# A change to a kernel

A Trainium2 kernel in raw Bass. Each change is traced through the code before it is run; then its result is given, and at the end why.

## The inputs

From the reference program:

~~~python
kernel_name = 'mk_conv_seq_d2_conv_nchw1024_r4_e644af'
~~~

The reference program's inputs, by name, type and shape:

~~~text
x: float32 [4, 256, 16, 16]
L0_conv_w1: float32 [64, 256, 1, 1]
L0_conv_gn1_scale: float32 [64]
L0_conv_gn1_bias: float32 [64]
L0_conv_w_off: float32 [27, 64, 3, 3]
L0_conv_b_off: float32 [27]
L0_conv_w2: float32 [64, 64, 3, 3]
L0_conv_gn2_scale: float32 [64]
L0_conv_gn2_bias: float32 [64]
L0_conv_w3: float32 [256, 64, 1, 1]
L0_conv_gn3_scale: float32 [256]
L0_conv_gn3_bias: float32 [256]
L1_conv_w1: float32 [64, 256, 1, 1]
L1_conv_peg_w: float32 [64, 1, 3, 3]
L1_conv_peg_b: float32 [64]
L1_conv_w2: float32 [64, 64, 3, 3]
L1_conv_w3: float32 [256, 64, 1, 1]
L1_conv_bn1_g: float32 [64]
L1_conv_bn1_b: float32 [64]
L1_conv_bn1_m: float32 [64]
L1_conv_bn1_v: float32 [64]
L1_conv_bn2_g: float32 [64]
L1_conv_bn2_b: float32 [64]
L1_conv_bn2_m: float32 [64]
L1_conv_bn2_v: float32 [64]
L1_conv_bn3_g: float32 [256]
L1_conv_bn3_b: float32 [256]
L1_conv_bn3_m: float32 [256]
L1_conv_bn3_v: float32 [256]
~~~

## The kernel

This version passes the check below. Parts that the changes do not touch are left out, as marked.

~~~python
from contextlib import ExitStack
import concourse.bass as bass
from concourse import mybir
P = 128
B, C, H, W = 4, 256, 16, 16
HALVES = 2
B2 = B // HALVES
N = H * W
CB = 64
TAPS = 9
OFF = 3 * TAPS
OFF_ROWS = 32
CH = C // P
PIX = B2 * N
NQ = N // P
T = B2 * NQ
ROWS_Q = H // NQ
PER_SLOT = 3
SLOT_OF = (1, 2, 0)
TURNS = TAPS // PER_SLOT
TAPS_A = 5
BANK = 512
V_MAIN = BANK // CB
UNITS = T * HALVES
ROOT_AT, NORMALISE_AT = 20, 22
WHOLE = UNITS - HALVES
THIRDS = tuple((i, j) for i in range(WHOLE) for j in range(TURNS)) + tuple(
    (WHOLE + h, j) for j in range(TURNS) for h in range(HALVES))
def third_after(t, k):
    return THIRDS.index((HALVES * t + 1, k // PER_SLOT)) + 1
def products_before(i, j):
    return i + 1 if i < WHOLE else WHOLE + HALVES * j + i - WHOLE + 1
HP, WP = H + 2, W + 2
EPS = 1e-5
QMAX = float(2 ** 15 - 1)
LEAST_MAX = 1e-12
ROUND = 1.5 * 2.0 ** 23
LAST_WHOLE = (1, 1)
SQRT2 = 1.4142135623730951
LEAST_POWER = 2.0 ** -14
# ... lines 41 to 45 left out
ALU = mybir.AluOpType
ACT = mybir.ActivationFunctionType
AX_X = mybir.AxisListType.X
(V_GN1S, V_GN1B, V_GN2S, V_GN2B, V_GN3S, V_GN3B, V_PEGB, V_BOFF, V_BNG, V_BNB, V_BNM, V_BNV) = (
    0, 1, 2, 3, 4, 8, 12, 13, 14, 18, 22, 26)
V_COLS = 30
Q_W1, Q_PEG, Q_W2, Q_W3 = 0, CH * CB, CH * CB + TAPS, CH * CB + TAPS + TAPS * CB
Q_COLS = Q_W3 + C
C_FOLD, C_COORD, C_ID, C_AVG8, C_DEV8 = 0, CB, CB + H, CB + H + P, CB + H + 2 * P
C_COLS = C_DEV8 + P
PIECES = ((0, 0, 0, 2), (1, 0, 0, 2), (0, 1, 0, 2), (1, 1, 0, 2))
IDLE = (7, 2, 3, 4, 8, 5, 1, 7, 7, 5, 0, 6, 0, 6, 0, 2, 0, 3)
def build(nc, x, first, pairs, consts, woff, grid, w2, w3, wq, out):
    with ExitStack() as ctx:
        def sb(name, shape, dt=F32):
            return ctx.enter_context(nc.sbuf_tensor(name, shape, dt))
        def ps(name, shape):
            return ctx.enter_context(nc.psum_tensor(name, shape, F32))
        def sem(name):
            return ctx.enter_context(nc.semaphore(name))
# ... lines 66 to 72 left out
        ident = consts_sb[:, C_ID:C_ID + P]
        avg8 = consts_sb[:, C_AVG8:C_AVG8 + P]
        dev8 = consts_sb[:, C_DEV8:C_DEV8 + P]
        fold = consts_sb[:, C_FOLD:C_FOLD + CB]
        coord = consts_sb[:, C_COORD:C_COORD + H]
# ... lines 78 to 89 left out
        feat_flat = sb("feat_flat", [P, PIX])
        om_sb = sb("om_sb", [P, PIX])
        omt_sb = sb("omt_sb", [P, B2, NQ, HALVES, OFF_ROWS])
        mask = sb("mask", [P, B2, NQ, HALVES, TAPS])
        hats = sb("hats", [P, T, HALVES, 2, TAPS, H])
        g_rows = [sb(f"g_rows{i}", [P, TAPS, H, W]) for i in range(3)]
        g_cols = [[sb(f"g_cols{t}{h}", [P, TAPS * NQ, P]) for h in range(HALVES)] for t in range(T)]
        v_sb = sb("v_sb", [P, B, NQ, TAPS, CB])
        feat2 = sb("feat2", [P, B2, N])
        spent = [g_cols[0][h][:].rearrange("p k n -> p (k n)") for h in range(HALVES)]
        SIZE = CH * PIX * HALVES
        def pieces(t):
            return t.rearrange("p (c b h n) -> p c b h n", c=CH, b=B2, h=HALVES)
        y0 = pieces(spent[0][:, 0:SIZE])
        act = sb("act", [P, B2, N])
        quot, res = (pieces(g_cols[1][h][:].rearrange("p k n -> p (k n)")[:, 0:SIZE]) for h in range(HALVES))
        pads = [sb(f"pad{i}", [P, B2, HALVES, HP, WP], BF16) for i in range(2)]
        raw = sb("raw", [P, B2, N])
        zeros = sb("zeros", [P, BANK], BF16)
        zero_sb = sb("zero_sb", [P, 1])
        one_sb = sb("one_sb", [P, 1])
        minus_round = sb("minus_round", [P, 1])
        eps_sb = sb("eps_sb", [P, 1])
        stats = sb("stats", [P, B2, 4, 6])
        mv = sb("mv", [P, B2, 4, 2])
        var = sb("var", [P, B2, 4])
        dev_sb = sb("dev_sb", [P, B2, 4])
        std = sb("std", [P, B2, 4])
        rstd = sb("rstd", [P, B2, 4])
        gn_scale = sb("gn_scale", [P, B2, 4])
        mean_gamma = sb("mean_gamma", [P, B2, 4])
        gn_bias = sb("gn_bias", [P, B2, 4])
        bn_std = sb("bn_std", [P, 4])
        bn_inv = sb("bn_inv", [P, 4])
        bn_off = sb("bn_off", [P, 4])
        piece_max = sb("piece_max", [P, B2, 4])
        mx = sb("mx", [P, 5, B2])
        unused = sb("unused", [P, B2 * P])
        least_scale = sb("least_scale", [P, 1])
        first_max = sb("first_max", [P, 5])
        first_scale = sb("first_scale", [P, 5])
        q_inv = sb("q_inv", [P, 5])
        q_scale = sb("q_scale", [P, 5])
        q_floor = sb("q_floor", [P, 1])
        bn_minus = sb("bn_minus", [P, 2])
        bn_mul = sb("bn_mul", [P, 4])
        slot = [ps(f"slot{i}", [P, 2 * BANK]) for i in range(3)]
        both_acc = ps("acc", [P, B2 * BANK])
        acc = [both_acc[:, BANK * b2:BANK * b2 + BANK] for b2 in range(B2)]
        small = [slot[2][:, BANK * b2:BANK * b2 + BANK] for b2 in range(B2)]
        first_in, pairs_in, consts_in, woff_in, grid_in, w2_in, w3_in, wq_in, stored = (
            sem(n) for n in ("first_in", "pairs_in", "consts_in", "woff_in", "grid_in", "w2_in", "w3_in", "wq_in", "stored"))
# ... lines 142 to 147 left out
        mv_ready = sem("mv_ready")
        sums_done = sem("sums_done")
        sq_ready = sem("sq_ready")
        sq_done = sem("sq_done")
        var_ready = sem("var_ready")
        std_ready = sem("std_ready")
        gn_ready = sem("gn_ready")
        feat_ready = sem("feat_ready")
# ... lines 156 to 180 left out
        max_ready = sem("max_ready")
        max_spread = sem("max_spread")
        relu_ready = sem("relu_ready")
        quot_ready = sem("quot_ready")
# ... lines 185 to 191 left out
        sum_ready = sem("sum_ready")
        half_ready = sem("half_ready")
        res_ready = sem("res_ready")
        chain = sem("dve_chain")
        block = ctx.enter_context(nc.Block())
        def window(tile, b2, k):
            dy, dx = k // 3, k % 3
            return tile[:, b2, dy:dy + H, dx:dx + W]
        def inner(tile, b2):
            return tile[:, b2, 1:1 + H, 1:1 + W]
        def image(t):
            return t.rearrange("p (y x) -> p y x", y=H)
        def conv3_out(c, h, b2):
            if b2 == 1 and c == 0:
                return acc[h][:, 0:N]
            bank = c * (1 - b2)
            return slot[h][:, BANK * bank:BANK * bank + N]
        def vars_of(b2):
            return acc[0][:, 0:4] if b2 == 0 else slot[1][:, BANK:BANK + 4]
        def sums_of(n, b2):
            return acc[0][:, N:N + 8] if n == 3 else small[b2][:, 0:8]
        SPREADS = (0, 1, 3, 4, 5)
        def spread_of(n, b2):
            return small[b2][:, P:2 * P]
        def last_out(c, b2):
            return ((slot[0], slot[1]), (both_acc, slot[2]))[b2][c][:].rearrange("p (h n) -> p h n", h=HALVES)[:, :, 0:N]
        def rows(h):
            return slice(CB * h, CB * h + CB)
        def flat(t):
            return t.rearrange("p h n -> p (h n)")
        x_v = x.rearrange("(h b) (c p) n -> b c p h n", h=HALVES, c=CH)
        out_v = out.rearrange("(h b) (c p) n -> b c p h n", h=HALVES, c=CH)
        @block.sync
        def _(sp):
            sp.dma_start(first_sb[:], first).then_inc(first_in, 16)
            sp.dma_start(x_sb[:, 1, 0], x_v[0, 1]).then_inc(x_in[0][1], 16)
            sp.dma_start(pairs_sb[:], pairs).then_inc(pairs_in, 16)
            for c in range(CH):
                sp.dma_start(x_sb[:, c, 1], x_v[1, c]).then_inc(x_in[1][c], 16)
            sp.dma_start(woff_sb[:], woff).then_inc(woff_in, 16)
            sp.dma_start(grid_sb[:], grid).then_inc(grid_in, 16)
            sp.dma_start(consts_sb[:], consts).then_inc(consts_in, 16)
            sp.dma_start(w2_sb[:], w2).then_inc(w2_in, 16)
            sp.dma_start(wq_sb[:], wq).then_inc(wq_in, 16)
            sp.dma_start(w3_sb[:], w3).then_inc(w3_in, 16)
            for i, (c, b2, h, n) in enumerate(PIECES):
                sp.wait_ge(res_ready, i + 1)
                if i == len(PIECES) - 1:
                    sp.wait_ge(half_ready, 1)
                sp.dma_start(out_v[b2, c, :, h:h + n], res[:, c, b2, h:h + n]).then_inc(stored, 16)
            sp.wait_ge(stored, 16 * len(PIECES))
        @block.gpsimd
        def _(pool):
            nc.gpsimd.memset(feat[:], 0.0).then_inc(pads_zero, 1)
            for t in pads:
                nc.gpsimd.memset(t[:], 0.0).then_inc(pads_zero, 1)
            for b2 in range(B2):
                pool.wait_ge(feat_ready, b2 + 1)
                nc.gpsimd.tensor_copy(image(feat_flat[:, N * b2:N * b2 + N]), inner(feat, b2)).then_inc(flat_ready, 1)
            pool.wait_ge(wq_ready, 1)
            nc.gpsimd.tensor_tensor(
                pegq[:], fold.unsqueeze(1).to_broadcast([P, TAPS, CB]),
                wqb[:, Q_PEG:Q_PEG + TAPS].unsqueeze(2).to_broadcast([P, TAPS, CB]), ALU.mult).then_inc(placed, 1)
        @block.tensor
        def _(pe):
            def idle(n, bank):
                for _ in range(n):
                    nc.tensor.matmul(bank, zeros[:, 0:P], zeros[:], start=True, stop=True)
            spare = slot[1][:, BANK:2 * BANK]
            pe.wait_ge(zeros_ready, 1)
            idle(IDLE[0], spare)
            def conv1(b2):
                for c in range(CH):
                    pe.wait_ge(x_in[b2][c], 16)
                    for h in range(HALVES):
                        mm = nc.tensor.matmul(acc[b2][rows(h), 0:N], w1_sb[:, c, :], x_sb[:, c, b2, h, :],
                                              start=(c == 0), stop=(c == CH - 1))
                mm.then_inc(conv1_done, 1)
            def pair_sums(n, b2):
                pe.wait_ge(mv_ready, n)
                nc.tensor.matmul(sums_of(n, b2)[:, 0:2], avg2, mv[:, b2, 0, :], start=True, stop=True)
                nc.tensor.matmul(sums_of(n, b2)[:, 4:5], dev2, mv[:, b2, 0, 0:1], start=True, stop=True
                                 ).then_inc(sums_done, 1)
            pe.wait_ge(first_in, 16)
            conv1(0)
            idle(IDLE[1], spare)
            pe.wait_ge(pairs_in, 16)
            pair_sums(1, 0)
            conv1(1)
            idle(IDLE[2], spare)
            pair_sums(2, 1)
            def om_step(b2, s):
                for p in range(2):
                    k = s + TAPS_A * p
                    if k < TAPS:
                        mm = nc.tensor.matmul(slot[0][CB * p:CB * p + CB, BANK * b2:BANK * b2 + N],
                                              woff_sb[:, k, :], window(feat, b2, k), start=(s == 0),
                                              stop=(k in (TAPS_A - 1, TAPS - 1)))
                return mm
            def om_turn(b2):
                pe.wait_ge(om_ready, b2 + 1)
                pe.wait_ge(om_rest_ready, b2 + 1)
                for q in range(NQ):
                    at = N * b2 + P * q
                    mm = nc.tensor.matmul(slot[1][:, BANK * b2 + CB * q:BANK * b2 + CB * q + CB],
                                          om_sb[:, at:at + P], fold, start=True, stop=True)
                mm.then_inc(omt_done, 1)
            pe.wait_ge(woff_in, 16)
            for b2 in range(B2):
                pe.wait_ge(feat_ready, b2 + 1)
                for s in range(TAPS_A):
                    mm = om_step(b2, s)
                    if b2 == 1 and s == 1:
                        pe.wait_ge(consts_in, 16)
                        om_turn(0)
                mm.then_inc(om_done, 1)
            v_banks = [small[0], small[1], acc[0], acc[1]]
            pe.wait_ge(w2_in, 16)
            def make_v(i):
                b2, q, h = i // 4, i // 2 % 2, i % 2
                pe.wait_ge(flat_ready, b2 + 1)
                if i >= 4:
                    pe.wait_ge(v_ready, i - 3)
                at = N * b2 + P * q
                lhs = feat_flat[rows(h), at:at + P]
                nc.tensor.matmul(v_banks[i % 4], lhs, w2_sb[rows(h), 0:BANK], start=True, stop=True
                                 ).then_inc(v_done, 1)
            def make_last_v(i):
                b2, q, h = i // 4, i // 2 % 2, i % 2
                at = BANK * h + CB * (i // 2)
                return nc.tensor.matmul(slot[0][:, at:at + CB], feat_flat[rows(h), N * b2 + P * q:N * b2 + P * q + P],
                                        w2_sb[rows(h), BANK:TAPS * CB], start=True, stop=True)
            for i in range(4):
                make_v(i)
# ... lines 326 to 328 left out
            for i in range(4, 2 * T):
                make_v(i)
                mm = make_last_v(i)
            mm.then_inc(v_done, 1)
            def turn(n):
                i, j = THIRDS[n]
                pe.wait_ge(g_ready, products_before(i, j))
                if n < TURNS:
                    pe.wait_ge(v_ready, (5, 6, 2 * T + 1)[n])
                else:
                    pe.wait_ge(g_copied, n - TURNS + 1)
                for k in range(PER_SLOT * j, PER_SLOT * j + PER_SLOT):
                    for q in range(NQ):
                        at = CB * (NQ * (k - PER_SLOT * j) + q)
                        for r in range(HALVES):
                            mm = nc.tensor.transpose(
                                slot[SLOT_OF[n % TURNS]][:, BANK * r + at:BANK * r + at + CB],
                                g_rows[i % 3][rows(r), k, ROWS_Q * q:ROWS_Q * q + ROWS_Q, :],
                                ident[rows(r), CB * r:CB * r + CB])
                mm.then_inc(turned, 1)
            def sample(t, first_tap, last_tap):
                b2, at = t // NQ, P * (t % NQ)
                for k in range(first_tap, last_tap + 1):
                    pe.wait_ge(g_copied, third_after(t, k))
                    for q in range(NQ):
                        for h in range(HALVES):
                            mm = nc.tensor.matmul(
                                acc[b2][rows(h), at:at + P], v_sb[:, B2 * h + b2, q, k, :],
                                g_cols[t][h][:, NQ * k + q, :],
                                start=(k == 0 and q == 0), stop=(k == TAPS - 1 and q == NQ - 1))
                return mm
            def turns(first, last):
                for n in range(first, last + 1):
                    turn(n)
# ... lines 363 to 374 left out
            turns(18, 20)
            pair_sums(3, 0)
            sample(2, 4, 6)
            turns(21, 23)
            sample(2, 7, 8)
            sample(3, 0, 1)
            def conv3(b2):
                pe.wait_ge(feat2_ready, b2 + 1)
                for c in range(CH):
                    if b2 == 1 and c == 1:
                        pe.wait_ge(norm3_ready, 2)
                    for h in range(HALVES):
                        mm = nc.tensor.matmul(conv3_out(c, h, b2), w3_sb[rows(h), h, P * c:P * c + P],
                                              feat2[rows(h), b2, :], start=True, stop=True)
                    mm.then_inc(conv3_done, 1)
            def eight_means(b2):
                pe.wait_ge(mv_ready, 4 + 2 * b2)
                nc.tensor.matmul(small[b2][:, 8:12], avg8, mv[:, b2, :, 0], start=True, stop=True)
                nc.tensor.matmul(small[b2][:, 12:16], dev8, mv[:, b2, :, 0], start=True, stop=True
                                 ).then_inc(sums_done, 1)
                nc.tensor.matmul(vars_of(b2), avg8, mv[:, b2, :, 1], start=True, stop=False,
                                 skip_group_check=True)
            def eight_vars(b2):
                pe.wait_ge(sq_ready, b2 + 1)
                nc.tensor.matmul(vars_of(b2), avg8, dev_sb[:, b2, :], start=False, stop=True,
                                 skip_group_check=True
                                 ).then_inc(sq_done, 1)
            def spread_max(n, b2=0):
                biased = n >= 3
                if biased:
                    pe.wait_ge(raw_ready, B2 * (n - 2))
                else:
                    pe.wait_ge(max_ready, SPREADS[n] - (n == 2 and b2 == 0))
                nc.tensor.matmul(spread_of(n, b2), mx[:, n, (b2, B2 - 1)[biased]:(b2, B2 - 1)[biased] + 1].to_broadcast([P, P]), ident,
                                 start=not biased, stop=True, is_transpose=not biased,
                                 skip_group_check=True).then_inc(max_spread, 1)
            def spread_bias(n):
                pe.wait_ge(quot_ready, CH * B2 + B2 * (n - 3) + 1)
                nc.tensor.matmul(spread_of(n, 0), bn_off[:, n - 3:n - 2].to_broadcast([P, P]), ident,
                                 start=True, stop=False, skip_group_check=True)
            pe.wait_ge(w3_in, 16)
            pe.wait_ge(g_copied, len(THIRDS))
            conv3(0)
            sample(3, 2, 8).then_inc(sampled, 1)
            eight_means(0)
            pair_sums(5, 1)
            eight_vars(0)
            pe.wait_ge(std_ready, 5)
            idle(IDLE[4], acc[0])
            conv3(1)
            pe.wait_ge(norm3_ready, 3)
            idle(IDLE[5], slot[0][:, BANK:2 * BANK])
            pe.wait_ge(half_read, 1)
            eight_means(1)
            idle(IDLE[6], slot[0][:, BANK:2 * BANK])
            eight_vars(1)
            idle(IDLE[7] + 4, slot[0][:, BANK:2 * BANK])
            spread_max(1)
            idle(IDLE[8], spare)
            for b2 in range(B2):
                for c in range(CH):
                    if (b2, c) == LAST_WHOLE:
                        pe.wait_ge(whole_by_dve, 1)
                    else:
                        pe.wait_ge(whole_by_act, CH * b2 + c + 1)
                    for h in range(HALVES):
                        mm = nc.tensor.matmul(acc[b2][rows(h), 0:N], w1q[:, CB * c:CB * c + CB],
                                              quot[:, c, b2, h, :], start=(c == 0), stop=(c == CH - 1))
                mm.then_inc(qconv_done, 1)
                if b2 == 1:
                    spread_max(2, 0)
                    idle(IDLE[17], spare)
                    spread_max(2, 1)
            idle(IDLE[9], spare)
            def parts_ready(n, b2):
                pe.wait_ge(lo_ready, HALVES * (B2 * (n - 2) + b2 + 1))
                pe.wait_ge(hi_ready, HALVES * (B2 * (n - 2) + b2 + 1))
            def window_conv(weights, pad, n):
                spread_bias(n + 1)
                for b2 in range(B2):
                    parts_ready(n, b2)
                    for k in range(TAPS):
                        for h in range(HALVES):
                            mm = nc.tensor.matmul(acc[b2][rows(h), 0:N], weights(k), window(pad[:, b2], h, k),
                                                  start=(k == 0), stop=(k == TAPS - 1))
                    mm.then_inc(qconv_done, 1)
                spread_max(n + 1)
                idle(IDLE[11 + 2 * (n - 2)], spare)
            pe.wait_ge(placed, 1)
            window_conv(lambda k: pegq[:, k, :], pads[0], 2)
            window_conv(lambda k: wqb[:, Q_W2 + CB * k:Q_W2 + CB * k + CB], pads[1], 3)
            for b2 in range(B2):
                if b2 == 0:
                    pe.wait_ge(whole_by_dve, 2)
                else:
                    pe.wait_ge(whole_by_act, CH * B2)
                for c in range(CH):
                    for h in range(HALVES):
                        mm = nc.tensor.matmul(last_out(c, b2)[:, h, :], w3q[rows(h), P * c:P * c + P],
                                              quot[:, 0, 0].rearrange("p b n -> p (b n)")[rows(h), N * b2:N * b2 + N],
                                              start=True, stop=True)
                    mm.then_inc(qconv_done, 1)
        @block.scalar
        def _(a):
# ... lines 479 to 482 left out
            def root(done, b2):
                a.wait_ge(var_ready, done)
                nc.scalar.activation(std[:, b2, 0:1], var[:, b2, 0:1], ACT.Sqrt, bias=eps_sb[:, 0:1]
                                     ).then_inc(std_ready, 1)
            def normalise(done, b2, dst, src, ready):
                a.wait_ge(gn_ready, 2 * done)
                nc.scalar.activation(dst, src, ACT.Relu, bias=gn_bias[:, b2, 0:1], scale=gn_scale[:, b2, 0:1]
                                     ).then_inc(ready, 1)
            root(1, 0)
            a.wait_ge(pads_zero, 1)
            normalise(1, 0, inner(feat, 0), image(acc[0][:, 0:N]), feat_ready)
            root(2, 1)
            normalise(2, 1, inner(feat, 1), image(acc[1][:, 0:N]), feat_ready)
            def copy_om_rest(b2):
                a.wait_ge(om_done, b2 + 1)
                nc.scalar.activation(om_sb[CB:P, N * b2:N * b2 + N], slot[0][CB:P, BANK * b2:BANK * b2 + N],
                                     ACT.Copy).then_inc(om_rest_ready, 1)
            def make_mask(b2):
                a.wait_ge(omt_ready, b2 + 1)
                nc.scalar.activation(mask[:, b2], omt_sb[:, b2, :, :, 2 * TAPS:OFF], ACT.Sigmoid
                                     ).then_inc(mask_ready, 1)
            def copy_omt(b2):
                a.wait_ge(omt_done, b2 + 1)
                nc.scalar.activation(omt_sb[:, b2].rearrange("p q h o -> p (q h o)"),
                                     slot[1][:, BANK * b2:BANK * b2 + NQ * CB], ACT.Copy).then_inc(omt_ready, 1)
                make_mask(b2)
            def distance(t):
                a.wait_ge(diff_ready, t - 1)
                v = hats[:, t].rearrange("p h a k y -> p (h a k y)")
                nc.scalar.activation(v, v, ACT.Abs).then_inc(abs_ready, 1)
                a.wait_ge(abs_ready, t - 1)
                nc.scalar.activation(v, v, ACT.Relu, bias=one_sb[:, 0:1], scale=-1.0).then_inc(relu1_ready, 1)
            v_banks = [small[0], small[1], acc[0], acc[1]]
            def copy_v(i):
                b2, q, h = i // 4, i // 2 % 2, i % 2
                a.wait_ge(v_done, i + 1)
                nc.scalar.activation(v_sb[:, B2 * h + b2, q, 0:V_MAIN, :].rearrange("p k o -> p (k o)"),
                                     v_banks[i % 4], ACT.Copy).then_inc(v_ready, 1)
# ... lines 521 to 534 left out
            def copy_g(n):
                i, j = THIRDS[n]
                per = PER_SLOT * NQ
                a.wait_ge(turned, n + 1)
                src = slot[SLOT_OF[n % TURNS]][:].rearrange("p (r n) -> p r n", r=HALVES)[:, :, 0:per * CB]
                dst = g_cols[i // HALVES][i % HALVES][:, per * j:per * j + per, :]
                nc.scalar.activation(dst.rearrange("p k (r n) -> p k r n", r=HALVES),
                                     src.rearrange("p r (k n) -> p k r n", k=per), ACT.Copy).then_inc(g_copied, 1)
# ... lines 543 to 556 left out
            def norm3(b2, pieces3=(0, 1, 2)):
                a.wait_ge(gn_ready, 2 * (5 + b2))
                for i in pieces3:
                    c, h = i // HALVES, i % HALVES
                    nc.scalar.activation(y0[:, c, b2, h, :], conv3_out(c, h, b2),
                                         ACT.Identity, bias=gn_bias[:, b2, i:i + 1], scale=gn_scale[:, b2, i:i + 1]
                                         ).then_inc(norm3_ready, 1)
            def relu0(b2):
                a.wait_ge(sum_ready, 4 * b2 + 4)
                nc.scalar.activation(flat(y0[:, 0, b2]), flat(y0[:, 0, b2]), ACT.Relu).then_inc(relu_ready, 1)
            def square4(b2):
                a.wait_ge(sums_done, 4 + 2 * b2)
                nc.scalar.activation(dev_sb[:, b2, :], small[b2][:, 12:16], ACT.Square).then_inc(sq_ready, 1)
            def root4(b2):
                a.wait_ge(sq_done, b2 + 1)
                nc.scalar.activation(std[:, b2, :], vars_of(b2), ACT.Sqrt, bias=eps_sb[:, 0:1]
                                     ).then_inc(std_ready, 1)
            square4(0)
            root(4, 1)
# ... lines 576 to 583 left out
            def high_part(dst, src, done):
                a.wait_ge(quot_ready, done)
                nc.scalar.activation(dst, src, ACT.Copy, scale=256.0).then_inc(hi_ready, 1)
            def byte(t, n, dt):
                return t.bitcast(dt).rearrange("p (n e) -> p n e", e=4)[:, :, n]
# ... lines 589 to 595 left out
            def high_parts(n, dst):
                for b2 in range(B2):
                    for h in range(HALVES):
                        src = byte(q2[rows(h), N * b2:N * b2 + N], 1, I8)
                        high_part(dst(b2, h), image(src), CH * B2 + B2 * (n - 2) + b2 + 1)
# ... lines 601 to 617 left out
        def _(dve):
            count = [0]
            def settle(ins):
                count[0] += 1
                ins.then_inc(chain, 1)
                dve.wait_ge(chain, count[0])
            def before_next(ins):
                count[0] += 1
                ins.then_inc(chain, 1)
            tt, ts, stt = nc.vector.tensor_tensor, nc.vector.tensor_scalar, nc.vector.scalar_tensor_tensor
            nc.vector.memset(zeros[:], 0.0).then_inc(zeros_ready, 1)
            nc.vector.memset(eps_sb[:], EPS)
            nc.vector.memset(zero_sb[:], 0.0)
# ... lines 631 to 633 left out
            dve.wait_ge(first_in, 16)
            ts(bn_std[:], vec[:, V_BNV:V_BNV + 4], EPS, None, ALU.add).then_inc(bn_var_ready, 1)
            def moments(b2):
                settle(nc.vector.bn_stats(stats[:, b2, 0, :], acc[b2][:, 0:N]))
                nc.vector.bn_aggr(mv[:, b2, 0, :], stats[:, b2, 0, :]).then_inc(mv_ready, 1)
            def pair_var(done, b2):
                dve.wait_ge(sums_done, done)
                sums = sums_of(done, b2)
                ts(var[:, b2, 0:1], sums[:, 4:5], sums[:, 4:5], sums[:, 1:2], ALU.mult, ALU.add
                   ).then_inc(var_ready, 1)
            def pair_scale(done, b2, gamma, beta):
                before_next(tt(mean_gamma[:, b2, 0:1], sums_of(done, b2)[:, 0:1], vec[:, gamma:gamma + 1], ALU.mult))
                dve.wait_ge(std_ready, min(done, 4))
                settle(nc.vector.reciprocal(rstd[:, b2, 0:1], std[:, b2, 0:1]))
                tt(gn_scale[:, b2, 0:1], rstd[:, b2, 0:1], vec[:, gamma:gamma + 1], ALU.mult).then_inc(gn_ready, 1)
                stt(gn_bias[:, b2, 0:1], mean_gamma[:, b2, 0:1], rstd[:, b2, 0:1], vec[:, beta:beta + 1], ALU.mult,
                    ALU.subtract, reverse1=True).then_inc(gn_ready, 1)
            dve.wait_ge(conv1_done, 1)
            moments(0)
# ... lines 653 to 658 left out
            def add_grid(b2):
                dve.wait_ge(om_done, b2 + 1)
                stt(om_sb[0:CB, N * b2:N * b2 + N], slot[0][0:CB, BANK * b2:BANK * b2 + N],
                    vec[0:CB, V_BOFF:V_BOFF + 1], grid_sb[:, N * b2:N * b2 + N], ALU.add, ALU.add
                    ).then_inc(om_ready, 1)
            def differences(t):
                dve.wait_ge(omt_ready, t // NQ + 1)
                return tt(hats[:, t].rearrange("p h a k y -> p h (a k) y"),
                          omt_sb[:, t // NQ, t % NQ, :, 0:2 * TAPS].unsqueeze(3).to_broadcast(
                              [P, HALVES, 2 * TAPS, H]),
                          coord.unsqueeze(1).unsqueeze(1).to_broadcast([P, HALVES, 2 * TAPS, H]), ALU.subtract)
            def make_hats(t):
                v = hats[:, t].rearrange("p h a k y -> p (h a k y)")
                settle(ts(v.bitcast(I32), v.bitcast(I32), 0x7FFFFFFF, None, ALU.bitwise_and))
                ts(v, v, 1.0, 1.0, ALU.min, ALU.subtract).then_inc(hats_made, 1)
            def apply_mask(t):
                if t < NQ:
                    dve.wait_ge(hats_made, t + 1)
                else:
                    dve.wait_ge(relu1_ready, t - 1)
                dve.wait_ge(mask_ready, t // NQ + 1)
                tt(hats[:, t, :, 1], hats[:, t, :, 1],
                   mask[:, t // NQ, t % NQ].unsqueeze(3).to_broadcast([P, HALVES, TAPS, H]), ALU.mult
                   ).then_inc(hats_ready, 1)
            def make_g(i, first_tap=0, last_tap=TAPS - 1):
                t, h = i // HALVES, i % HALVES
                taps = slice(first_tap, last_tap + 1)
                shape = [P, last_tap + 1 - first_tap, H, W]
                dve.wait_ge(hats_ready, t + 1)
                if i >= 3:
                    dve.wait_ge(turned, TURNS * (i - 2))
                tt(g_rows[i % 3][:, taps], hats[:, t, h, 1, taps].unsqueeze(3).to_broadcast(shape),
                   hats[:, t, h, 0, taps].unsqueeze(2).to_broadcast(shape), ALU.mult).then_inc(g_ready, 1)
            dve.wait_ge(grid_in, 16)
            dve.wait_ge(consts_in, 16)
            add_grid(0)
            dve.wait_ge(bn_std_ready, 1)
            settle(nc.vector.reciprocal(bn_std[:], bn_std[:]))
            settle(tt(bn_inv[:], bn_std[:], vec[:, V_BNG:V_BNG + 4], ALU.mult))
            settle(tt(bn_off[:], bn_inv[:], vec[:, V_BNM:V_BNM + 4], ALU.mult))
            settle(tt(bn_off[:], vec[:, V_BNB:V_BNB + 4], bn_off[:], ALU.subtract))
            settle(stt(bn_off[:, 0:1], bn_inv[:, 0:1], vec[:, V_PEGB:V_PEGB + 1], bn_off[:, 0:1], ALU.mult, ALU.add))
            settle(ts(bn_minus[:], bn_off[:, 0:2], -1.0, None, ALU.mult))
            dve.wait_ge(omt_done, 1)
            nc.vector.tensor_copy(omt_sb[:, 0].rearrange("p q h o -> p (q h o)"), slot[1][:, 0:NQ * CB]
                                  ).then_inc(omt_ready, 1)
            settle(differences(0))
            make_hats(0)
            add_grid(1)
            apply_mask(0)
            make_g(0)
            make_g(1)
            settle(differences(1))
            make_hats(1)
            apply_mask(1)
# ... lines 714 to 721 left out
            def make_third(j, h):
                make_g(WHOLE + h, PER_SLOT * j, PER_SLOT * j + PER_SLOT - 1)
# ... lines 724 to 730 left out
            dve.wait_ge(wq_in, 16)
            settle(ts(wq_mag[:].bitcast(I32), wq_sb[:].bitcast(I32), 0x7FFFFFFF, None, ALU.bitwise_and))
            settle(ts(wq_mag[:], wq_mag[:], SQRT2, 1e-20 * SQRT2, ALU.mult, ALU.add))
            pair_var(3, 0)
            make_third(2, 1)
            pair_scale(3, 0, V_GN2S, V_GN2B)
            settle(ts(wq_mag[:].bitcast(I32), wq_mag[:].bitcast(I32), 0x7F800000, None, ALU.bitwise_and))
            settle(ts(wq_mag[:], wq_mag[:], LEAST_POWER, 1.0, ALU.max, ALU.min))
            dve.wait_ge(sign_ready, 1)
            tt(wqb[:], wq_mag[:], wq_sign[:], ALU.mult).then_inc(wq_ready, 1)
            tt(w1q[:], wq_mag[:, Q_W1:Q_W1 + CH * CB], wq_sign[:, Q_W1:Q_W1 + CH * CB], ALU.mult).then_inc(wq_ready, 1)
            def eight_moments(b2):
                for c in range(CH):
                    dve.wait_ge(conv3_done, CH * b2 + c + 1)
                    for h in range(HALVES):
                        last = nc.vector.bn_stats(stats[:, b2, HALVES * c + h, :],
                                                  conv3_out(c, h, b2))
                    settle(last)
                    for i in range(HALVES * c, HALVES * c + HALVES):
                        last = nc.vector.bn_aggr(mv[:, b2, i, :], stats[:, b2, i, :])
                last.then_inc(mv_ready, 1)
            def eight_scale(b2):
                dve.wait_ge(sq_ready, b2 + 1)
                before_next(tt(mean_gamma[:, b2, :], small[b2][:, 8:12], vec[:, V_GN3S:V_GN3S + CH * HALVES],
                               ALU.mult))
                dve.wait_ge(std_ready, 5 + b2)
                settle(nc.vector.reciprocal(rstd[:, b2, :], std[:, b2, :]))
                tt(gn_scale[:, b2, :], rstd[:, b2, :], vec[:, V_GN3S:V_GN3S + CH * HALVES], ALU.mult
                   ).then_inc(gn_ready, 1)
                settle(tt(dev_sb[:, b2, :], rstd[:, b2, :], mean_gamma[:, b2, :], ALU.mult))
                tt(gn_bias[:, b2, :], vec[:, V_GN3B:V_GN3B + CH * HALVES], dev_sb[:, b2, :], ALU.subtract
                   ).then_inc(gn_ready, 1)
            def norm3(b2):
                dve.wait_ge(gn_ready, 2 * (5 + b2))
                ts(y0[:, 1, b2, 1, :], conv3_out(1, 1, b2), gn_scale[:, b2, 3:4],
                   gn_bias[:, b2, 3:4], ALU.mult, ALU.add).then_inc(half_read, 1)
            def add_residual(b2, order):
                for i, normed in order:
                    c, h = i // HALVES, i % HALVES
                    if normed:
                        dve.wait_ge(norm3_ready, 3 * b2 + normed)
                    else:
                        dve.wait_ge(half_read, b2 + 1)
                    last = nc.vector.tensor_tensor_reduce(y0[:, c, b2, h, :], y0[:, c, b2, h, :], x_sb[:, c, b2, h, :],
                                                          1.0, 0.0, ALU.add, ALU.max, piece_max[:, b2, i:i + 1])
                    last.then_inc(sum_ready, 1)
            def largest(b2):
                dve.wait_ge(sum_ready, 4 * b2 + 4)
                if b2 == B2 - 1:
                    nc.vector.tensor_reduce(mx[:, 1, 0:1], piece_max[:].rearrange("p b i -> p (b i)"), AX_X, ALU.max
                                            ).then_inc(max_ready, 1)
                return ts(flat(y0[:, 1, b2]), flat(y0[:, 1, b2]), 0.0, None, ALU.max)
            def first_half_max(n, floor):
                dve.wait_ge(max_spread, SPREADS[n] - 1)
                settle(nc.vector.tensor_reduce(first_max[:, n:n + 1], spread_of(n, 0), AX_X, ALU.max))
                settle(ts(first_scale[:, n:n + 1], first_max[:, n:n + 1], floor, 1.0 / QMAX, ALU.max, ALU.mult))
            def make_scale(n, floor):
                dve.wait_ge(max_spread, SPREADS[n])
                settle(nc.vector.tensor_tensor_reduce(unused[:, 0:P], spread_of(n, n == 2),
                                                      zero_sb[:].to_broadcast([P, P]), 1.0 / QMAX,
                                                      floor, ALU.add, ALU.max,
                                                      q_scale[:, n:n + 1]))
                settle(nc.vector.reciprocal(q_inv[:, n:n + 1], q_scale[:, n:n + 1]))
            eight_moments(0)
            dve.wait_ge(sampled, 2)
            moments(1)
            pair_var(5, 1)
            pair_scale(5, 1, V_GN2S, V_GN2B)
            eight_scale(0)
            norm3(0)
            eight_moments(1)
            add_residual(0, ((3, 0), (0, 1), (1, 2), (2, 3)))
            largest(0)
            eight_scale(1)
            norm3(1)
            add_residual(1, ((3, 0), (0, 1), (1, 2), (2, 3)))
            last = largest(1)
            settle(last)
            make_scale(1, least_scale[:, 0:1])
            def quotient(n, dst, src):
                ts(dst, src, q_inv[:, n:n + 1], ROUND, ALU.mult, ALU.add).then_inc(quot_ready, 1)
            def byte(t, n, dt):
                return t.bitcast(dt).rearrange("p (n e) -> p n e", e=4)[:, :, n]
            def low_part(dst, src, done):
                dve.wait_ge(quot_ready, done)
                nc.vector.tensor_copy(dst, src).then_inc(lo_ready, 1)
            for i in range(B2 * CH):
                b2, c = i // CH, i % CH
# ... lines 819 to 822 left out
            last_q = flat(quot[:, CH - 1, B2 - 1])
            ts(last_q, last_q, ROUND, None, ALU.subtract).then_inc(whole_by_dve, 1)
            q2 = quot[:, 0, 0].rearrange("p b n -> p (b n)")
            def parts(n, srcs, dst):
                if n > 2:
                    done = HALVES * B2 * (n - 2)
                    dve.wait_ge(hi_ready, done)
                    dve.wait_ge(lo_ready, done)
                def quotients(b2):
                    if n > 2:
                        dve.wait_ge(act_ready, B2 * (n - 3) + b2 + 1)
                    quotient(n, q2[:, N * b2:N * b2 + N], srcs[b2])
                def low_parts(b2):
                    for h in range(HALVES):
                        low = byte(q2[rows(h), N * b2:N * b2 + N], 0, U8)
                        low_part(dst(b2, h), image(low), CH * B2 + B2 * (n - 2) + b2 + 1)
                quotients(0)
                if n == 4:
                    dve.wait_ge(quot_ready, CH * B2 + 2 * B2 + 1)
                    ts(q2[:, 0:N], q2[:, 0:N], ROUND, None, ALU.subtract).then_inc(whole_by_dve, 1)
                    quotients(1)
                    before_next(ts(bn_mul[:, 2:4], bn_inv[:, 2:4], q_scale[:, 4:5], None, ALU.mult))
                else:
                    low_parts(0)
                    quotients(1)
                    low_parts(1)
            for b2 in range(B2):
                dve.wait_ge(qconv_done, b2 + 1)
                nc.vector.tensor_reduce(mx[:, 2, b2:b2 + 1], acc[b2][:, 0:N], AX_X, ALU.max,
                                        apply_absolute_value=True).then_inc(max_ready, 1)
                if b2 == 0:
                    settle(ts(q_floor[:], q_inv[:, 1:2], LEAST_MAX, None, ALU.mult))
            first_half_max(2, q_floor[:, 0:1])
            make_scale(2, first_scale[:, 2:3])
            parts(2, [acc[b2][:, 0:N] for b2 in range(B2)], lambda b2, h: inner(pads[0][0:CB, b2], h))
            settle(tt(q_scale[:, 2:3], q_scale[:, 2:3], q_scale[:, 1:2], ALU.mult))
            settle(tt(bn_mul[:, 0:1], q_scale[:, 2:3], bn_inv[:, 0:1], ALU.mult))
            for n in (3, 4):
                for b2 in range(B2):
                    dve.wait_ge(qconv_done, B2 * (n - 2) + b2 + 1)
                    if n == 4:
                        dve.wait_ge(act_ready, b2 + 1)
                    top = mx[:, n, b2:b2 + 1]
                    least = mx[:, n, b2 - 1:b2] if b2 > 0 else bn_minus[:, n - 3:n - 2]
                    if b2 > 0:
                        dve.wait_ge(raw_ready, B2 * (n - 3) + b2)
                    nc.vector.tensor_tensor_reduce(raw[:, b2, :], acc[b2][:, 0:N],
                                                   bn_mul[:, n - 3:n - 2].to_broadcast([P, N]), 1.0,
                                                   least, ALU.mult, ALU.max, top
                                                   ).then_inc(raw_ready, 1)
                make_scale(n, least_scale[:, 0:1])
                parts(n, [act[:, b2, :] for b2 in range(B2)],
                      (lambda b2, h: inner(pads[1][0:CB, b2], h)))
                if n == 3:
                    settle(tt(bn_mul[:, 1:2], q_scale[:, 3:4], bn_inv[:, 1:2], ALU.mult))
                    tt(w3q[:], wq_mag[:, Q_W3:Q_W3 + C], wq_sign[:, Q_W3:Q_W3 + C], ALU.mult).then_inc(wq_ready, 1)
            dve.wait_ge(chain, count[0])
            for i, (c, b2, h, n) in enumerate(PIECES):
                dve.wait_ge(qconv_done, 3 * B2 + i + 1)
                stt(res[:, c, b2], last_out(c, b2), bn_mul[:, 2 + c:3 + c],
                    y0[:, c, b2], ALU.mult, ALU.add).then_inc(sum_ready, 1)
            dve.wait_ge(sum_ready, 4 * B2 + len(PIECES))
            ts(res[:, c, b2, 1, :], res[:, c, b2, 1, :], bn_off[:, 2 + c:3 + c], 0.0, ALU.add, ALU.max
               ).then_inc(half_ready, 1)
def kernel(**inputs):
# ... lines 888 to 891 left out
    a = {k: np.asarray(v) for k, v in inputs.items()}
    first = np.zeros((P, CH * CB + V_COLS), f)
    first[:, 0:CH * CB] = a["L0_conv_w1"][:, :, 0, 0].reshape(CB, CH, P).transpose(2, 1, 0).reshape(P, CH * CB)
    vec = first[:, CH * CB:]
    def both(col, v):
        vec[:CB, col] = v
        vec[CB:, col] = v
# ... lines 899 to 905 left out
    for col, p in ((V_BNG, "g"), (V_BNB, "b"), (V_BNM, "m"), (V_BNV, "v")):
        both(col, a["L1_conv_bn1_" + p])
        both(col + 1, a["L1_conv_bn2_" + p])
        vec[:, col + 2:col + 4] = a["L1_conv_bn3_" + p].reshape(CH, P).T
    consts = np.zeros((P, C_COLS), f)
    eye = np.eye(P, dtype=f)
    consts[:, C_ID:C_ID + P] = eye
    pairs = np.zeros((P, 2 * P), f)
    for g, t, at_avg, at_dev in ((2, pairs, 0, P), (8, consts, C_AVG8, C_DEV8)):
        mean = np.kron(np.eye(P // g, dtype=f), np.full((g, g), 1.0 / g, f))
# ... lines 916 to 919 left out
    consts[:, C_COORD:C_COORD + H] = np.arange(H, dtype=f)
    woff = np.zeros((HALVES, CB, TAPS, HALVES, OFF_ROWS), f)
    for h in range(HALVES):
        woff[h, :, :, h, 0:OFF] = a["L0_conv_w_off"].reshape(OFF, CB, TAPS).transpose(1, 2, 0)
    grid = np.zeros((HALVES, OFF_ROWS, B2, H, W), f)
    for k in range(TAPS):
        grid[:, k] = np.arange(W, dtype=f) + (k % 3 - 1)
        grid[:, TAPS + k] = (np.arange(H, dtype=f) + (k // 3 - 1))[:, None]
    w2 = np.zeros((HALVES, CB, TAPS * CB), f)
    w2[:] = a["L0_conv_w2"].reshape(CB, CB, TAPS).transpose(1, 2, 0).reshape(CB, TAPS * CB)
# ... lines 930 to 944 left out
    args = [nc.dram_tensor(k, v.shape, F32, kind="ExternalInput").ap() for k, v in arrays.items()]
    out = nc.dram_tensor("out", (B, C, N), F32, kind="ExternalOutput").ap()
# ... lines 947 to 950 left out
~~~

## The check

Each version is built for the chip and then run in the instruction-level simulator with its race detector on. The run must end, and the outputs must be finite and agree with the reference within bounds. A version can fail by a data race, a semaphore race, a deadlock, NaN or inf, wrong values, a read of memory that it has not written, or a refusal by the build. The simulator fills memory that was never written with NaN and refuses most reads of bytes that still belong to an earlier tile. The race detector takes semaphore waits and drains, with what follows from them, as order. Queue order serves between TensorE's matmuls and transposes, except in the row-tile case below; on another engine it does not order a compute instruction's write after an earlier compute instruction's read, whatever the distance. It also counts as data races, when nothing orders them, two engines on one PSUM bank and 32-partition quadrant, reads included; two matmuls from different row tiles of one tiling mode into one bank and quadrant; and two Pool instructions in which different Q7 cores both read or both write the same 16 partitions, the cores being counted from each operand's start partition. A wait on an engine's compute instruction covers its earlier compute instructions. Most reads of SBUF or PSUM bytes last written under another tensor's name are refused, padding included.

## Change 1, to the kernel above

~~~diff
--- before.py
+++ after.py
@@ -105,7 +105,7 @@
         quot, res = (pieces(g_cols[1][h][:].rearrange("p k n -> p (k n)")[:, 0:SIZE]) for h in range(HALVES))
         pads = [sb(f"pad{i}", [P, B2, HALVES, HP, WP], BF16) for i in range(2)]
         raw = sb("raw", [P, B2, N])
-        zeros = sb("zeros", [P, BANK], BF16)
+        zeros = sb("zeros", [P, P], BF16)
         zero_sb = sb("zero_sb", [P, 1])
         one_sb = sb("one_sb", [P, 1])
         minus_round = sb("minus_round", [P, 1])
@@ -207,12 +207,12 @@
             bank = c * (1 - b2)
             return slot[h][:, BANK * bank:BANK * bank + N]
         def vars_of(b2):
-            return acc[0][:, 0:4] if b2 == 0 else slot[1][:, BANK:BANK + 4]
+            return small[0][:, 16:20] if b2 == 0 else slot[1][:, BANK:BANK + 4]
         def sums_of(n, b2):
             return acc[0][:, N:N + 8] if n == 3 else small[b2][:, 0:8]
         SPREADS = (0, 1, 3, 4, 5)
         def spread_of(n, b2):
-            return small[b2][:, P:2 * P]
+            return small[0][:, P + P * b2:2 * P + P * b2]
         def last_out(c, b2):
             return ((slot[0], slot[1]), (both_acc, slot[2]))[b2][c][:].rearrange("p (h n) -> p h n", h=HALVES)[:, :, 0:N]
         def rows(h):
@@ -256,7 +256,8 @@
         def _(pe):
             def idle(n, bank):
                 for _ in range(n):
-                    nc.tensor.matmul(bank, zeros[:, 0:P], zeros[:], start=True, stop=True)
+                    nc.tensor.matmul(bank.rearrange("p (r n) -> p r n", n=P), zeros[:],
+                                     zeros[:].unsqueeze(1).to_broadcast([P, BANK // P, P]), start=True, stop=True)
             spare = slot[1][:, BANK:2 * BANK]
             pe.wait_ge(zeros_ready, 1)
             idle(IDLE[0], spare)
@@ -390,10 +391,13 @@
             def eight_means(b2):
                 pe.wait_ge(mv_ready, 4 + 2 * b2)
                 nc.tensor.matmul(small[b2][:, 8:12], avg8, mv[:, b2, :, 0], start=True, stop=True)
-                nc.tensor.matmul(small[b2][:, 12:16], dev8, mv[:, b2, :, 0], start=True, stop=True
-                                 ).then_inc(sums_done, 1)
-                nc.tensor.matmul(vars_of(b2), avg8, mv[:, b2, :, 1], start=True, stop=False,
-                                 skip_group_check=True)
+                mm = nc.tensor.matmul(small[b2][:, 12:16], dev8, mv[:, b2, :, 0], start=True, stop=True)
+                if b2 == 1:
+                    mm.then_inc(sums_done, 1)
+                mm = nc.tensor.matmul(vars_of(b2), avg8, mv[:, b2, :, 1], start=True, stop=False,
+                                      skip_group_check=True)
+                if b2 == 0:
+                    mm.then_inc(sums_done, 1)
             def eight_vars(b2):
                 pe.wait_ge(sq_ready, b2 + 1)
                 nc.tensor.matmul(vars_of(b2), avg8, dev_sb[:, b2, :], start=False, stop=True,
@@ -418,9 +422,9 @@
             sample(3, 2, 8).then_inc(sampled, 1)
             eight_means(0)
             pair_sums(5, 1)
+            idle(2, acc[0])
             eight_vars(0)
-            pe.wait_ge(std_ready, 5)
-            idle(IDLE[4], acc[0])
+            idle(6, acc[0])
             conv3(1)
             pe.wait_ge(norm3_ready, 3)
             idle(IDLE[5], slot[0][:, BANK:2 * BANK])
@@ -443,7 +447,7 @@
                 mm.then_inc(qconv_done, 1)
                 if b2 == 1:
                     spread_max(2, 0)
-                    idle(IDLE[17], spare)
+                    idle(1, spare)
                     spread_max(2, 1)
             idle(IDLE[9], spare)
             def parts_ready(n, b2):
@@ -750,7 +754,10 @@
                         last = nc.vector.bn_aggr(mv[:, b2, i, :], stats[:, b2, i, :])
                 last.then_inc(mv_ready, 1)
             def eight_scale(b2):
-                dve.wait_ge(sq_ready, b2 + 1)
+                if b2 == 0:
+                    dve.wait_ge(std_ready, 5)
+                else:
+                    dve.wait_ge(sq_ready, b2 + 1)
                 before_next(tt(mean_gamma[:, b2, :], small[b2][:, 8:12], vec[:, V_GN3S:V_GN3S + CH * HALVES],
                                ALU.mult))
                 dve.wait_ge(std_ready, 5 + b2)
@@ -780,14 +787,11 @@
                     nc.vector.tensor_reduce(mx[:, 1, 0:1], piece_max[:].rearrange("p b i -> p (b i)"), AX_X, ALU.max
                                             ).then_inc(max_ready, 1)
                 return ts(flat(y0[:, 1, b2]), flat(y0[:, 1, b2]), 0.0, None, ALU.max)
-            def first_half_max(n, floor):
-                dve.wait_ge(max_spread, SPREADS[n] - 1)
-                settle(nc.vector.tensor_reduce(first_max[:, n:n + 1], spread_of(n, 0), AX_X, ALU.max))
-                settle(ts(first_scale[:, n:n + 1], first_max[:, n:n + 1], floor, 1.0 / QMAX, ALU.max, ALU.mult))
             def make_scale(n, floor):
                 dve.wait_ge(max_spread, SPREADS[n])
-                settle(nc.vector.tensor_tensor_reduce(unused[:, 0:P], spread_of(n, n == 2),
-                                                      zero_sb[:].to_broadcast([P, P]), 1.0 / QMAX,
+                cols = B2 * P if n == 2 else P
+                settle(nc.vector.tensor_tensor_reduce(unused[:, 0:cols], small[0][:, P:P + cols],
+                                                      zero_sb[:].to_broadcast([P, cols]), 1.0 / QMAX,
                                                       floor, ALU.add, ALU.max,
                                                       q_scale[:, n:n + 1]))
                 settle(nc.vector.reciprocal(q_inv[:, n:n + 1], q_scale[:, n:n + 1]))
@@ -851,9 +855,8 @@
                 nc.vector.tensor_reduce(mx[:, 2, b2:b2 + 1], acc[b2][:, 0:N], AX_X, ALU.max,
                                         apply_absolute_value=True).then_inc(max_ready, 1)
                 if b2 == 0:
-                    settle(ts(q_floor[:], q_inv[:, 1:2], LEAST_MAX, None, ALU.mult))
-            first_half_max(2, q_floor[:, 0:1])
-            make_scale(2, first_scale[:, 2:3])
+                    settle(ts(q_floor[:], q_inv[:, 1:2], LEAST_MAX / QMAX, None, ALU.mult))
+            make_scale(2, q_floor[:, 0:1])
             parts(2, [acc[b2][:, 0:N] for b2 in range(B2)], lambda b2, h: inner(pads[0][0:CB, b2], h))
             settle(tt(q_scale[:, 2:3], q_scale[:, 2:3], q_scale[:, 1:2], ALU.mult))
             settle(tt(bn_mul[:, 0:1], q_scale[:, 2:3], bn_inv[:, 0:1], ALU.mult))
~~~

### Trace

1. The hunks in order.
- `zeros` shrinks from [P, 512] to [P, 128] bf16 (SBUF).
- `vars_of(0)` moves from `acc[0][:, 0:4]` to `small[0][:, 16:20]` (slot[2], first bank).
- `spread_of` puts both halves in `small[0]`: columns 128:256 and 256:384.
- `idle` writes the bank as [P, 4, 128], with a broadcast moving operand.
- `eight_means(0)` increments `sums_done` on its third matmul.
- `idle(2, acc[0])` is added before `eight_vars(0)`; `pe.wait_ge(std_ready, 5)` is removed; `idle(6, acc[0])` follows.
- `idle(IDLE[17], spare)` becomes `idle(1, spare)`.
- `eight_scale(0)` waits on `std_ready` 5 in place of `sq_ready` 1.
- `first_half_max` is removed; `make_scale(2)` reads 256 columns of `small[0]`.
- `q_floor` is divided by QMAX and passed to `make_scale(2, ...)`.

2. The new `idle` operands. The stationary operand is [128, 128] bf16. The moving operand is [128, 4, 128] with step 0 in the middle dimension, 512 elements, and the output is 512 fp32, one bank. Partitions still come from dim 0. `nc.vector.memset(zeros[:], 0.0).then_inc(zeros_ready, 1)` covers all the bytes read. The Trainium skill does not say whether a step-0 moving operand is accepted, so a small risk of refusal stays open.

3. `sums_done` counts in TensorE order: `pair_sums(1,0)` 1, `pair_sums(2,1)` 2, `pair_sums(3,0)` 3, `eight_means(0)` 4, `pair_sums(5,1)` 5, `eight_means(1)` 6. This fits `square4`'s `4 + 2 * b2` and `pair_var(5, 1)`. Each `eight_means` call still increments once, so the counts are unchanged. `square4(0)` reads `small[0][:, 12:16]` after 4, which now includes the third matmul into the same bank. That pair is ordered.

4. Written-bits of `vars_of(0)`. `eight_means(0)` ends with `start=True, stop=False` into `small[0][:, 16:20]`, and `eight_vars(0)` adds with `start=False`. Between them stand `pair_sums(5, 1)`, whose `sums_of(5, 1)` is `small[1][:, 0:8]`, the other bank of slot[2], and `idle(2, acc[0])`, a bank of `both_acc`. The Trainium skill, "PSUM — Partial Sum Buffer", states that a first matmul clears bits only in its own bank, and leaves data alone. So columns 16:20 keep their bits and columns 8:16 keep their values. The sum is right.

5. Readers of bank `small[0]` at this point. `eight_vars(0)` waits on `sq_ready` 1, so it follows `square4(0)`. `root4(0)` waits on `sq_done` 1. `std_ready` counts: `root(1,0)` 1, `root(2,1)` 2, the root of `pair_var(3,0)` 3, `root(4,1)` 4, `root4(0)` 5, matching `5 + b2` in `eight_scale`. VectorE's read of `small[0][:, 8:12]` now waits on `std_ready` 5, after ScalarE's last read of that bank. No two engines meet there.

6. The added `idle(2, acc[0])` writes all of bank `acc[0]`. Who used it last? `sample(0..1)` wrote `acc[0][:, 0:256]` and `pair_sums(3, 0)` wrote `acc[0][:, 256:264]`. VectorE read it in `moments(0)`, `pair_var(3,0)` and `pair_scale(3,0)`. ScalarE read it in the normalise that makes `feat2[:, 0]`, behind `gn_ready`. `conv3(0)` waits on `feat2_ready` 1, and `eight_means(0)` waits on `mv_ready` 4, raised by VectorE after those reads. `conv3_out(c, h, 0)` lies in `slot[h]`, not in `acc`. Both idles on `acc[0]` are ordered, given that `feat2_ready` comes from that normalise; the call itself is in left-out lines.

7. The removed `pe.wait_ge(std_ready, 5)`. It kept the idle off `acc[0]` until `root4(0)` had read the old `vars_of(0)`, which is no longer needed. What else did it order? `conv3(1)` follows it:
- c=0: `conv3_out(0, h, 1)` is `acc[h][:, 0:N]`, so h=0 writes bank `acc[0]` and h=1 writes bank `acc[1]`, all 128 partitions.
- c=1: bank = 1·(1−1) = 0, so `slot[h][:, 0:N]`, behind `pe.wait_ge(norm3_ready, 2)`.

8. Writes to `acc[1]` in `conv3(1)`. It holds `sample(2..3)`, read by `moments(1)` and by the ScalarE normalise for `feat2[:, 1]`. `pair_sums(5, 1)` waits on `mv_ready` 5, which covers `moments(1)`. `pe.wait_ge(feat2_ready, 2)` covers the normalise. Ordered.

9. Writes to `acc[0]` in `conv3(1)`, c=0, h=0: `nc.tensor.matmul(conv3_out(c, h, b2), w3_sb[rows(h), h, ...], feat2[rows(h), b2, :], ...)`. Contraction is over 64 partitions from 0, output over 128: row tile 0 of a 64-row tiling mode. The neighbouring idles use the full 128-row array, another mode, so queue order serves. Which earlier matmuls of that mode wrote `acc[0]` from row tile 64? `make_v(i)` with `v_banks[i % 4]`: `acc[0]` gets i = 2, 6 with h = 0, and `acc[1]` gets i = 3, 7 with h = 1. Same row tile per bank as `conv3(1)`, and long since waited on through `v_ready`. No cross-tile pair arises.

10. c=1 of `conv3(1)` overwrites bank 0 of `slot[0]` and `slot[1]`, which hold pieces 0 and 1 of `conv3(0)`. ScalarE's `norm3(0)` reads them and raises `norm3_ready` to 2. VectorE's `eight_moments(0)` reads are covered by `mv_ready` 4. The removed wait carried nothing here, since `norm3(0)` waits on `gn_ready` 10, which itself follows `std_ready` 5.

11. Could the new waits form a cycle? VectorE runs `pair_scale(5,1)` (needs `std_ready` 4), then waits for 5. `root4(0)` needs `sq_done` 1, from `eight_vars(0)`, which needs `square4(0)` and stands behind `pair_sums(5, 1)`, whose `mv_ready` 5 VectorE raises before `pair_scale(5,1)`. The VectorE wait on 5 already stood two statements lower in `eight_scale`. TensorE lost a wait. No cycle.

12. The spreads. `spread_max(1)` writes `small[0][:, 128:256]` after `max_ready` 1, unchanged. `max_spread` counts: `spread_max(1)` 1, `(2,0)` 2, `(2,1)` 3, n=3 4, n=4 5, matching `SPREADS`. `spread_max(2,0)` waits on `max_ready` 2, raised by VectorE after `make_scale(1)` read the bank. `spread_max(2,1)` waits on 3 and writes 256:384 with `start=True`; that clears bits only, so 128:256 keeps its data. With `first_half_max` gone, no VectorE read of `small[0]` lies between the two writes. `make_scale(2)` waits on `max_spread` 3 and reads 128:384, both freshly written. `unused` is [P, 256], so `unused[:, 0:256]` fits. One PSUM input only.

13. The next write, `spread_bias(3)`, waits on `quot_ready` 5, from `quotients(0)` of `parts(2)`, after `make_scale(2)` settled. For n = 1, 3, 4 the read is 128:256, equal to the old `spread_of(n, False)`.

14. Values. Before: `first_scale` = max(max0, LEAST_MAX·q_inv1)/QMAX, then max(max1/QMAX, `first_scale`). After: max over 256 columns of value/QMAX, seeded with LEAST_MAX/QMAX·q_inv1. These agree up to rounding of the floor. `q_floor` is settled before use. The removed block's only semaphore wait was `max_spread` 2, subsumed by 3; `chain` is counted by `count`.

15. Weighing. No printed line leaves an access unordered, and counts and values hold. The riskiest accesses are `idle(2, acc[0])` and `conv3(1)` without the removed wait, closed by `pe.wait_ge(mv_ready, 4 + 2 * b2)` and `pe.wait_ge(feat2_ready, b2 + 1)`. The ScalarE order of roots and normalises is partly in left-out lines. A refusal of the broadcast moving operand is the lesser risk. The version is expected to pass.

Verdict before the run: it passes the check (chance of passing: 77 in 100).

### Result

The version passed the check. It also gave the right result on a Trainium2 chip.

## Why change 1 passed

A near version failed with a data race:

~~~text
PsumBankConflict: PSUM bank conflict (core 0): Activation READ(slot2) and the earlier PE WRITE(slot2) both use PSUM bank 4, partitions 0-31, and nothing orders them: the earlier instruction is PE instruction #503 and engine Activation is only synchronized with PE instructions through #502.
Prior Instruction I-707 :  PE Matmult out=[dt.float32@slot2_set+16:[[1024, 128], [1, 4]]] in=[dt.float32@mv_set+1:[[16, 128], [2, 4]], dt.float32@consts_sb_set+208:[[464, 128], [1, 128]]] start_tensor_calc=True stop_tensor_calc=False tile_size=(128, 128) tile_position=(0, 0) 
[cut]
~~~

From that version to this one:

~~~diff
--- before.py
+++ after.py
@@ -106,5 +106,5 @@
         pads = [sb(f"pad{i}", [P, B2, HALVES, HP, WP], BF16) for i in range(2)]
         raw = sb("raw", [P, B2, N])
-        zeros = sb("zeros", [P, BANK], BF16)
+        zeros = sb("zeros", [P, P], BF16)
         zero_sb = sb("zero_sb", [P, 1])
         one_sb = sb("one_sb", [P, 1])
@@ -257,5 +257,6 @@
             def idle(n, bank):
                 for _ in range(n):
-                    nc.tensor.matmul(bank, zeros[:, 0:P], zeros[:], start=True, stop=True)
+                    nc.tensor.matmul(bank.rearrange("p (r n) -> p r n", n=P), zeros[:],
+                                     zeros[:].unsqueeze(1).to_broadcast([P, BANK // P, P]), start=True, stop=True)
             spare = slot[1][:, BANK:2 * BANK]
             pe.wait_ge(zeros_ready, 1)
@@ -391,8 +392,11 @@
                 pe.wait_ge(mv_ready, 4 + 2 * b2)
                 nc.tensor.matmul(small[b2][:, 8:12], avg8, mv[:, b2, :, 0], start=True, stop=True)
-                nc.tensor.matmul(small[b2][:, 12:16], dev8, mv[:, b2, :, 0], start=True, stop=True
-                                 ).then_inc(sums_done, 1)
-                nc.tensor.matmul(vars_of(b2), avg8, mv[:, b2, :, 1], start=True, stop=False,
-                                 skip_group_check=True)
+                mm = nc.tensor.matmul(small[b2][:, 12:16], dev8, mv[:, b2, :, 0], start=True, stop=True)
+                if b2 == 1:
+                    mm.then_inc(sums_done, 1)
+                mm = nc.tensor.matmul(vars_of(b2), avg8, mv[:, b2, :, 1], start=True, stop=False,
+                                      skip_group_check=True)
+                if b2 == 0:
+                    mm.then_inc(sums_done, 1)
             def eight_vars(b2):
                 pe.wait_ge(sq_ready, b2 + 1)
~~~

The tight spot is `vars_of(0)`, now `small[0][:, 16:20]`. It shares a bank with `small[0][:, 12:16]`, which ScalarE reads in `square4(0)` after `a.wait_ge(sums_done, 4 + 2 * b2)`, count 4. The Trainium skill, "PSUM — Partial Sum Buffer", gives the rule: two engines on one bank and quadrant collide even at disjoint columns. `if b2 == 0: mm.then_inc(sums_done, 1)` puts count 4 on the third matmul of `eight_means(0)`, so the read follows all three writes.

The near version incremented on the `dev8` matmul. Its message names I-707: output `slot2_set+16`, 4 columns, weights `consts_sb_set+208` (`C_AVG8` = 64 + 16 + 128), start without stop. That is the third matmul, PE #503, while Activation was synchronized only through #502. The reader is cut from the message and is likely `square4(0)`. Message and skill page agree; the near version on a chip is not run.

The early increment also stands in the original kernel, where `vars_of(0)` was `acc[0][:, 0:4]`, another bank. It stays for `b2 == 1` because `vars_of(1)` lies in `slot[1]`. Later, `eight_vars(0)` waits on `sq_ready` 1, and `eight_scale(0)` reads the bank after `std_ready` 5.

The trace in hindsight. Step 3 decided it: count 4 of `sums_done` "now includes the third matmul into the same bank". Steps 4 and 5 closed the written-bits and the other readers of `small[0]`. Step 15 ranked `idle(2, acc[0])` and `conv3(1)` as riskiest, while the near version failed at the pair in step 3.

Steps 5, 6, 8, 10 and 11 rested partly on left-out lines: the ScalarE order of roots, normalises and `norm3`, and the source of `feat2_ready`. The race detector's pass settles those orderings for the check. The build and the chip run settle step 2's doubt about the step-0 moving operand for this shape.

To carry over. When a matmul output moves into a PSUM bank that another engine reads, check that what the reader waits on covers the last matmul into that bank before the read, for example by an increment on that matmul or on a later one, even where the columns differ.
